# Ordering of the indirect output scatters on the Pool queue

A Trainium2 kernel in raw Bass, reviewed for correctness before it was run.

## The reference

~~~python
import numpy as np
import jax
import jax.numpy as jnp
def _softmax(x, axis=-1):
    return jax.nn.softmax(x, axis=axis)
def _gelu(x):
    return jax.nn.gelu(x, approximate=True)
def _silu(x):
    return jax.nn.silu(x)
def _sigmoid(x):
    return jax.nn.sigmoid(x)
def _layernorm(x, axis=-1, eps=1e-05):
    m = jnp.mean(x, axis=axis, keepdims=True)
    v = jnp.var(x, axis=axis, keepdims=True)
    return (x - m) / jnp.sqrt(v + eps)
def _scatter_add(tgt, idx, src, axis=0):
    return tgt.at[idx].add(src)
def _segment_sum(src, seg, n):
    return jax.ops.segment_sum(src, seg, n)
kernel_name = 'mk_gnn_ffn_d1_gnn_r8_dfbb2b'
def setup_inputs(seed: int=0):
    np.random.seed(seed)
    _w = jnp.asarray
    def _rec_inputs():
        import jax
        import jax.numpy as jnp
        _gk = jax.random.key(seed)
        x = -0.0003713 + 1 * jax.random.normal(jax.random.fold_in(_gk, 1), (6250, 256), jnp.float32)
        src = jax.random.randint(jax.random.fold_in(_gk, 2), (100000,), 0, 6250, jnp.int32)
        dst = jnp.minimum((6250 * jax.random.uniform(jax.random.fold_in(_gk, 3), (100000,)) ** 2.0).astype(jnp.int32), 49999)
        _o = jnp.argsort(dst, stable=True)
        src = src[_o]
        dst = dst[_o]
        return (x, src, dst)
    x, src, dst = _rec_inputs()
    def _L0_gnn_setup():
        import jax, jax.numpy as jnp
        import numpy as np
        N, IN_CH, HEADS, OUT_CH, E = (6250, 256, 4, 64, 100000)
        key = jax.random.key(seed)
        k1, k2, k3, k4, k5 = jax.random.split(key, 5)
        x = jax.random.normal(k1, (N, IN_CH), dtype=jnp.float32)
        edge_index = jax.random.randint(k2, (2, E), 0, N, dtype=jnp.int64)
        bw = float(np.sqrt(6.0 / (IN_CH + HEADS * OUT_CH)))
        ba = float(np.sqrt(6.0 / (HEADS + OUT_CH)))
        weight = jax.random.uniform(k3, (IN_CH, HEADS * OUT_CH), jnp.float32, -bw, bw)
        attn_l = jax.random.uniform(k4, (HEADS, OUT_CH), jnp.float32, -ba, ba)
        attn_r = jax.random.uniform(k5, (HEADS, OUT_CH), jnp.float32, -ba, ba)
        return {'x': x, 'edge_index': edge_index, 'weight': weight, 'attn_l': attn_l, 'attn_r': attn_r}
    _L0_gnn_all = _L0_gnn_setup()
    _L0_gnn_in = {k: v for k, v in _L0_gnn_all.items() if k in ('weight', 'attn_l', 'attn_r')}
    del _L0_gnn_all
    def _L0_ffn_setup():
        import jax, jax.numpy as jnp
        import numpy as np
        NUM_EXPERTS = 8
        TOP_K = 2
        B, S, D = (8, 1024, 256)
        def _moe(tokens, router_w, w1, b1, w2, b2):
            N = tokens.shape[0]
            E = router_w.shape[0]
            logits = tokens.astype(jnp.float32) @ router_w.astype(jnp.float32).T
            probs = jax.nn.softmax(logits, axis=-1)
            rw, re = jax.lax.top_k(probs, TOP_K)
            if TOP_K > 1:
                rw = rw / jnp.maximum(rw.sum(-1, keepdims=True), 1e-12)
            rw = rw.astype(tokens.dtype)
            combine = jnp.zeros((N, E), tokens.dtype).at[jnp.arange(N)[:, None], re].set(rw)
            out = tokens
            for e in range(E):
                h = jax.nn.gelu(tokens @ w1[e] + b1[e], approximate=False)
                y = h @ w2[e] + b2[e]
                out = out + combine[:, e:e + 1] * y
            return out
        key = jax.random.key(seed)
        ks = jax.random.split(key, 4)
        scale = 1.0 / np.sqrt(D).astype(np.float32)
        return {'input_embeddings': jax.random.normal(ks[0], (B, S, D), jnp.float32), 'router_w': jax.random.normal(ks[1], (NUM_EXPERTS, D), jnp.float32) * scale, 'w1': jax.random.normal(ks[2], (NUM_EXPERTS, D, D), jnp.float32) * scale, 'b1': jnp.zeros((NUM_EXPERTS, D), jnp.float32), 'w2': jax.random.normal(ks[3], (NUM_EXPERTS, D, D), jnp.float32) * scale, 'b2': jnp.zeros((NUM_EXPERTS, D), jnp.float32)}
    _L0_ffn_all = _L0_ffn_setup()
    _L0_ffn_in = {k: v for k, v in _L0_ffn_all.items() if k in ('router_w', 'w1', 'b1', 'w2', 'b2')}
    del _L0_ffn_all
    return {'x': x, 'src': src, 'dst': dst, 'L0_gnn_weight': _L0_gnn_in['weight'], 'L0_gnn_attn_l': _L0_gnn_in['attn_l'], 'L0_gnn_attn_r': _L0_gnn_in['attn_r'], 'L0_ffn_router_w': _L0_ffn_in['router_w'], 'L0_ffn_w1': _L0_ffn_in['w1'], 'L0_ffn_b1': _L0_ffn_in['b1'], 'L0_ffn_w2': _L0_ffn_in['w2'], 'L0_ffn_b2': _L0_ffn_in['b2']}
def reference(x, src, dst, L0_gnn_weight, L0_gnn_attn_l, L0_gnn_attn_r, L0_ffn_router_w, L0_ffn_w1, L0_ffn_b1, L0_ffn_w2, L0_ffn_b2):
    import jax
    import jax.numpy as jnp
    def _L0_gnn_ref(x, edge_index, weight, attn_l, attn_r):
        import jax, jax.numpy as jnp
        import numpy as np
        N, IN_CH, HEADS, OUT_CH, E = (6250, 256, 4, 64, 100000)
        heads, out_ch = attn_l.shape
        n = x.shape[0]
        xt = jnp.matmul(x, weight).reshape(-1, heads, out_ch)
        row, col = (edge_index[0], edge_index[1])
        alpha_l = jnp.einsum('ehd,hd->eh', xt[row], attn_l)
        alpha_r = jnp.einsum('ehd,hd->eh', xt[col], attn_r)
        alpha = jax.nn.softmax(jax.nn.leaky_relu(alpha_l + alpha_r, 0.01), axis=1)
        tmp = jnp.einsum('nh,nhd->nd', alpha[:n], xt[col[:n]])
        out = jnp.broadcast_to(tmp[:, None, :], (n, heads, out_ch))
        return out.reshape(n, heads * out_ch)
    def _L0_ffn_ref(input_embeddings, router_w, w1, b1, w2, b2):
        import jax, jax.numpy as jnp
        import numpy as np
        NUM_EXPERTS = 8
        TOP_K = 2
        B, S, D = (8, 1024, 256)
        def _moe(tokens, router_w, w1, b1, w2, b2):
            N = tokens.shape[0]
            E = router_w.shape[0]
            logits = tokens.astype(jnp.float32) @ router_w.astype(jnp.float32).T
            probs = jax.nn.softmax(logits, axis=-1)
            rw, re = jax.lax.top_k(probs, TOP_K)
            if TOP_K > 1:
                rw = rw / jnp.maximum(rw.sum(-1, keepdims=True), 1e-12)
            rw = rw.astype(tokens.dtype)
            combine = jnp.zeros((N, E), tokens.dtype).at[jnp.arange(N)[:, None], re].set(rw)
            out = tokens
            for e in range(E):
                h = jax.nn.gelu(tokens @ w1[e] + b1[e], approximate=False)
                y = h @ w2[e] + b2[e]
                out = out + combine[:, e:e + 1] * y
            return out
        b, s, d = input_embeddings.shape
        tokens = input_embeddings.reshape(b * s, d)
        return _moe(tokens, router_w, w1, b1, w2, b2).reshape(b, s, d)
    edge_index = jnp.stack([src, dst])
    x = x + _L0_gnn_ref(_layernorm(x, axis=-1), edge_index, L0_gnn_weight, L0_gnn_attn_l, L0_gnn_attn_r)
    x = x + _L0_ffn_ref(_layernorm(x, axis=-1)[None], L0_ffn_router_w, L0_ffn_w1, L0_ffn_b1, L0_ffn_w2, L0_ffn_b2)[0]
    return x
_drawn_inputs = setup_inputs
def setup_inputs(seed=0):
    import zlib
    import numpy as np
    out = dict(_drawn_inputs(seed))
    spreads = {'L0_ffn_b1': (0.0, 0.353), 'L0_ffn_b2': (0.0, 0.1)}
    factors = {}
    for name, (base, spread) in spreads.items():
        noise = np.random.default_rng([zlib.crc32(name.encode()), seed]).standard_normal(out[name].shape)
        drawn = base * np.exp(spread * noise) if base else spread * noise
        out[name] = jnp.asarray(drawn.astype(out[name].dtype))
    for name, factor in factors.items():
        out[name] = (out[name] * factor).astype(out[name].dtype)
    return out
~~~

## The kernel before

This version passed the check below.

Parts that the change does not touch are left out, as marked.

~~~python
import itertools
import concourse.bass as bass
from concourse import mybir
from contextlib import ExitStack
N, D, H, C, E = 6250, 256, 4, 64, 8
P = 128
KT = D // P
TILES = -(-N // P)
GT = 7
GROUPS = TILES // GT
LAST = N - (P - 1) * TILES
TAIL = N - (TILES - 1) * P
EPS = 1e-5
SLOPE = 0.01
SPLIT = 64.0
UNSPLIT = 1.0 / (SPLIT * SPLIT)
H_SPLIT = 8.0
H_UNSPLIT = 1.0 / (H_SPLIT * SPLIT)
LOW = -1e30
ROUND = 12582912.0
RSTD, SHIFT, COMB = D, D + 1, D + 2
ROW = D + 2 + E
RING = 2 * GT
PIECES = 2 * E
STAGE = 4
DUMMY = TILES
EXT = D + 2 * H
EARLY = 3
XT_RING = 3
PACE = 5
HEAD_PIECES = 2
VARS = 2 * GT + GT
XPAIRS = -(-GT // 2)
assert HEAD_PIECES + 2 * GROUPS == PIECES
EDGES = 100000
# ... lines 36 to 50 left out
PAIRS = walk()
NP = len(PAIRS)
NEW = [None] + [next(e for e in PAIRS[j] if e not in PAIRS[j - 1]) for j in range(1, NP)]
SEEN = [max((k for k in range(j) if NEW[j] in PAIRS[k]), default=-1) for j in range(1, NP)]
assert len(set(PAIRS)) == NP == E * (E - 1) // 2
EXTRAS = NP - 1
PREPS = EXTRAS + TILES
PICKS = TILES + EXTRAS
ITEMS = [(k, None) for k in range(EXTRAS)] + [(EXTRAS + q, n) for q in range(TILES) for n in range(2)]
ROWS_RING = 16
FIRST_ROWS = 8
X2_RING = 4
SCATTER_LAG = 15
PACK = 4
WORDS = -(-TILES // PACK)
EXTRA_WORDS = -(-EXTRAS // PACK)
LAG = 2
COUPLES = (TILES + 1) // 2
MARKED = (0, 4, 8, 12, 16, 20, 23, 25)
MARKS = len(MARKED) - 1
assert MARKED[-1] == COUPLES
RINGS = 3
WIDE = 96
APART = 16
def build(nc, x, src, dst, weight, attn_l, attn_r, router_w, w1, b1, w2, b2, out):
    fp32, fp16 = mybir.dt.float32, mybir.dt.float16
    i32, u32 = mybir.dt.int32, mybir.dt.uint32
    ALU = mybir.AluOpType
    ACT = mybir.ActivationFunctionType
    X = mybir.AxisListType.X
    ENG = mybir.EngineType
    table = nc.dram_tensor("token_table", (P * TILES, ROW), fp32, kind="Internal").ap()
    ctx = ExitStack()
    with ctx:
        def sb(name, shape, dt=fp32):
            return ctx.enter_context(nc.sbuf_tensor(name, shape, dt))
        def sem(name):
            return ctx.enter_context(nc.semaphore(name))
        def sems(name, n):
            return [sem(f"{name}{i}") for i in range(n)]
        bank = [ctx.enter_context(nc.psum_tensor(f"bank{i}", [P, 512], fp32)) for i in range(8)]
# ... lines 92 to 245 left out
        s_x = sems("x_loaded", 2)
        s_stat = sem("edge_tile_stats")
        s_var = sem("variances_ready")
        s_root = sem("roots_ready")
        s_tr = sem("edge_tile_transposed")
        s_xT = sem("edge_tile_in_sbuf")
        s_proj = sem("edge_tile_projected")
        s_xta = sem("projection_in_sbuf")
        s_shift = sem("scores_shifted")
        s_exp = sem("scores_exp")
        s_prod = sem("projections_weighted")
        s_x1 = sem("x1_ready")
        s_x1tr = sem("x1_transposed")
        s_x1sb = sem("x1_transposed_in_sbuf")
        s_logit = sem("logits_done")
        s_scaled = sem("logits_scaled")
        s_gap = sem("logit_gap")
        s_gapexp = sem("logit_gap_exp")
        s_comb = sem("combine_ready")
        s_store = sems("rows_stored", 2)
        s_hot = sem("pairs_marked")
        s_running = sem("pairs_counted")
        s_rank = sem("ranks_done")
        s_ranked = sem("ranks_read")
        v_e = sem("vector_edge_chain")
        v_r = sem("vector_route_chain")
        v_s = sem("vector_stats_chain")
        s_total = sem("totals_done")
        s_totals_sb = sem("totals_in_sbuf")
        s_start = sem("starts_done")
        s_hotted = sem("lanes_marked")
        s_tiled = sem("tiles_marked")
        s_val_t = sem("tokens_by_column_marked")
        s_val_p = sem("tokens_by_row_marked")
        s_pick = sem("picks_made")
        s_order_t = sem("order_turned_in_sbuf")
        s_picked = sem("orders_picked")
        s_order = sem("order_done")
        s_order_sb = sem("order_in_sbuf")
        s_begun = sem("tiles_begun")
        s_uv = sem("experts_of_tiles")
        s_parts = sem("experts_of_tiles_in_parts")
        s_uv_sb = sem("experts_of_tiles_in_sbuf")
        s_cut = sem("cuts_begun")
        s_cut_n = sem("cuts_counted")
        s_extra = sem("extra_tiles_in_sbuf")
        s_zero = sem("accumulators_zeroed")
        v_o = sem("vector_order_chain")
        v_c = sem("vector_cut_chain")
        s_rows = sems("sorted_rows_gathered", ROWS_RING)
        s_x2_new = sem("extra_rows_normal")
        s_x2 = sem("sorted_rows_normal")
        s_back = sem("sorted_transposed")
        s_sx_hi = sem("sorted_hi")
        s_sx_lo = sem("sorted_lo")
        s_h = sem("first_product_done")
        s_gelu = sem("gelu_done")
        s_hhi = sem("h_hi_ready")
        s_hlo = sem("h_lo_ready")
        s_y = sem("second_product_done")
        s_acc = sem("accumulated")
        s_out = sem("out_stored")
        def at_least(eng, s, count):
            if count > 0:
                eng.wait_ge(s, count)
        class Chain:
            def __init__(self, eng, s):
                self.eng, self.s, self.n = eng, s, 0
            def ready(self):
                at_least(self.eng, self.s, self.n)
            def __call__(self, ins):
                self.n += 1
                return ins.then_inc(self.s, 1)
        def x_rows(ap, g):
            return ap[0:(P - 1) * TILES, :].rearrange("(p t) d -> p t d", t=TILES)[:, g * GT:(g + 1) * GT, :]
        def logit_bank(g):
            return bank[6][:, (g % 2) * 256:(g % 2) * 256 + GT * E].rearrange("p (t e) -> p t e", e=E)
        def logit_wide(g, t):
            return bank[6][:, (g % 2) * 256 + t * E:(g % 2) * 256 + t * E + WIDE]
        rank_bank = bank[7][:, 0:GT * NP].rearrange("p (t n) -> p t n", n=NP)
        def pairs_of_tiles():
            return [(b, min(b + 2, GT)) for b in range(0, GT, 2)]
        def pieces_of(g):
            return range(HEAD_PIECES + 2 * g, HEAD_PIECES + 2 * g + 2)
        def piece(n):
            return n % 2, n // 2
        def load_edges(eng, n, edge):
            eng.dma_start(index[:, n, :], edge[0:P * TILES].rearrange("(p t) -> p t", t=TILES)).then_inc(s_index, 16)
        def last_item(k):
            return k if k < EXTRAS else EXTRAS + 2 * (k - EXTRAS) + 1
        SUMS = {}
        count = 0
        for i, (k, n) in enumerate(ITEMS):
            if i >= LAG:
                count += 1
                SUMS[i - LAG] = count
            if n in (None, 0) and EXTRAS <= k + 2 < PREPS:
                count += 2
        for i in range(len(ITEMS) - LAG, len(ITEMS)):
            count += 1
            SUMS[i] = count
        block = ctx.enter_context(nc.Block())
        @block.sync
        def _(sp):
            load_edges(sp, 0, dst)
            def load_x(g):
                b = g % 2
                at_least(sp, s_x1, g)
                for begin, end in ((0, 112), (112, P - 1)):
                    sp.dma_start(xres[begin:end, b, :, :], x_rows(x, g)[begin:end, :, :]).then_inc(s_x[b], 16)
                own = max(0, min(GT, LAST - g * GT))
                first = (P - 1) * TILES + g * GT
                if own > 0:
                    sp.dma_start(xres[P - 1:P, b, 0:own, :], x[first:first + own, :].rearrange("(p t) d -> p t d", p=1)).then_inc(s_x[b], 16)
                if own < GT:
                    sp.dma_start(xres[P - 1:P, b, own:GT, :], x[0:GT - own, :].rearrange("(p t) d -> p t d", p=1)).then_inc(s_x[b], 16)
            def load_piece(n):
                which, e = piece(n)
                at_least(sp, s_piece_lo, n - STAGE + 1)
                sp.dma_start(stage[:, n % STAGE, :].rearrange("p (k n) -> p k n", k=KT),
                             (w1, w2)[which][e, :, :].rearrange("(k p) n -> p k n", p=P)).then_inc(s_stage[n % STAGE], 16)
            for n in range(HEAD_PIECES):
                load_piece(n)
            sp.wait_ge(s_stat, GT)
            load_x(0)
            for n in pieces_of(0):
                load_piece(n)
            def store(g):
                sp.wait_ge(s_comb, g + 1)
                sp.dma_start(table.rearrange("(p t) c -> p t c", t=TILES)[:, g * GT:(g + 1) * GT, :],
                             row_out[:, g % 2, :, :]).then_inc(s_store[g % 2], 16)
            for g in range(GROUPS):
                if g + 1 < GROUPS:
                    load_x(g + 1)
                if g > 0:
                    store(g - 1)
                if g + 1 < GROUPS:
                    for n in pieces_of(g + 1):
                        load_piece(n)
            store(GROUPS - 1)
        def x_count(g):
            return 16 * sum(2 + (LAST - k * GT > 0) + (LAST - k * GT < GT) for k in range(g % 2, g + 1, 2))
        @block.gpsimd
        def _(pool):
            nc.gpsimd.memset(ident[:], 1.0).then_inc(s_const, 1)
            nc.gpsimd.memset(before[:], 1.0).then_inc(s_const, 1)
            nc.gpsimd.memset(spare[:], 1.0).then_inc(s_const, 1)
            nc.gpsimd.memset(b2_parts[:, :, 0:D], 0.0).then_inc(s_const, 1)
            nc.gpsimd.memset(eights[:], 0.0).then_inc(s_const, 1)
            nc.gpsimd.memset(ones16[:], 1.0).then_inc(s_const, 1)
            pool.wait_ge(s_const, 1)
            nc.gpsimd.affine_select(out=ident[:], in_=ident[:], compare_op=ALU.is_equal, fill=0.0, base=0,
                                    pattern=[[-1, P]], channel_multiplier=1).then_inc(s_const, 1)
            def gather(t):
                at_least(pool, s_stat, t - RING + 1)
                at_least(pool, s_tr, t - RING + 1)
                at_least(pool, s_xta, t - PACE)
                for n in range(2):
                    nc.gpsimd.indirect_dma_start(
                        out=xds[:, t % RING, n, :], out_offset=None, in_=x,
                        in_offset=bass.IndirectOffsetOnAxis(ap=index[:, n, t:t + 1].bitcast(u32), axis=0),
                    ).then_inc(s_gather[t % RING], 16)
            pool.wait_ge(s_index, 16 * 2)
            for t in range(GT):
                gather(t)
                if t == 0:
                    pool.wait_ge(s_const, 2)
                    nc.gpsimd.affine_select(out=before[:], in_=before[:], compare_op=ALU.is_gt, fill=0.0, base=0,
                                            pattern=[[1, P]], channel_multiplier=-1).then_inc(s_const, 1)
                if t == 1:
                    nc.gpsimd.iota(token[:], pattern=[[1, TILES]], base=0, channel_multiplier=TILES,
                                   allow_small_or_imprecise_dtypes=True).then_inc(s_const, 1)
            for t in range(GT, GT + EARLY):
                gather(t)
            for g in range(GROUPS):
                for t in range((g + 1) * GT + EARLY, min((g + 2) * GT + EARLY, TILES)):
                    gather(t)
                if g == 0:
                    nc.gpsimd.iota(iota[:], pattern=[[1, P]], base=0, channel_multiplier=0,
                                   allow_small_or_imprecise_dtypes=True).then_inc(s_const, 1)
                    nc.gpsimd.iota(lanes[:], pattern=[[1, P], [0, 2]], base=0, channel_multiplier=0,
                                   allow_small_or_imprecise_dtypes=True).then_inc(s_const, 1)
                    nc.gpsimd.iota(columns[:], pattern=[[2, COUPLES], [1, 2]], base=0, channel_multiplier=0,
                                   allow_small_or_imprecise_dtypes=True).then_inc(s_const, 1)
                    nc.gpsimd.iota(iota_p[:], pattern=[[1, 1]], base=0, channel_multiplier=1,
                                   allow_small_or_imprecise_dtypes=True).then_inc(s_const, 1)
                    nc.gpsimd.iota(iota_tile[:], pattern=[[P, TILES]], base=0, channel_multiplier=0,
                                   allow_small_or_imprecise_dtypes=True).then_inc(s_const, 1)
            def gather_rows(k):
                column = TILES + k if k < EXTRAS else k - EXTRAS
                if k >= ROWS_RING:
                    pool.wait_ge(s_acc, SUMS[last_item(k - ROWS_RING)])
                elif k >= FIRST_ROWS:
                    pool.wait_ge(s_acc, SUMS[last_item(k - FIRST_ROWS)])
                nc.gpsimd.indirect_dma_start(
                    out=rows[:, k % ROWS_RING, :], out_offset=None, in_=table,
                    in_offset=bass.IndirectOffsetOnAxis(ap=order[:, column:column + 1], axis=0),
                ).then_inc(s_rows[k % ROWS_RING], 16)
            def scatter(q):
                pool.wait_ge(s_acc, SUMS[last_item(EXTRAS + q)])
                at_least(pool, s_out, 16 * q)
                n = TAIL if q == TILES - 1 else P
                nc.gpsimd.indirect_dma_start(
                    out=out, out_offset=bass.IndirectOffsetOnAxis(ap=order[0:n, q:q + 1], axis=0),
                    in_=acc[0:n, q, :], in_offset=None,
                ).then_inc(s_out, 16)
            pool.wait_ge(s_order_sb, 1)
            pool.wait_ge(s_store[0], 16 * ((GROUPS + 1) // 2))
            pool.wait_ge(s_store[1], 16 * (GROUPS // 2))
            for k in range(PREPS):
                gather_rows(k)
                if k - SCATTER_LAG >= EXTRAS:
                    scatter(k - SCATTER_LAG - EXTRAS)
            for q in range(TILES - SCATTER_LAG, TILES):
                scatter(q)
            pool.wait_ge(s_out, 16 * TILES)
        @block.scalar
        def _(act):
            load_edges(act, 1, src)
            act.dma_start(w_raw[:], weight.rearrange("(k p) n -> p k n", p=P)).then_inc(s_w_raw, 16)
            for n, a in ((0, attn_r), (1, attn_l)):
                act.dma_start(attn[:, n, :, :], a.partition_broadcast(P)).then_inc(s_attn, 16)
            act.dma_start(router_in[:], router_w).then_inc(s_small, 16)
            act.dma_start(b1_in[:], b1.rearrange("e (h f) -> (e h) f", h=KT)).then_inc(s_small, 16)
            for part in (0, 32):
                act.dma_start(b2_in[part:part + 1, :, :], b2.rearrange("(o e) d -> o e d", o=1)).then_inc(s_small, 16)
            def piece_hi(n):
                which, e = piece(n)
                act.wait_ge(s_stage[n % STAGE], 16 * (n // STAGE + 1))
                nc.scalar.activation(w_hi[which][:, e, :, :].rearrange("p k n -> p (k n)"), stage[:, n % STAGE, :],
                                     ACT.Copy, scale=SPLIT).then_inc(s_piece_hi, 1)
            def edge_to_sbuf(t):
                act.wait_ge(s_tr, t + 1)
                nc.scalar.copy(xT[:, t % XT_RING, :, :, :].rearrange("p n k c -> p (n k c)"), bank[t % 2][:]).then_inc(s_xT, 1)
            def projection_to_sbuf(t):
                g = t // GT
                act.wait_ge(s_proj, t + 1)
                if t % GT == 0:
                    at_least(act, s_prod, g - 1)
                nc.scalar.copy(xta[:, g % 2, t % GT, :], bank[2 + t % 2][:, 0:EXT]).then_inc(s_xta, 1)
            def edge_exp(g):
                act.wait_ge(s_shift, g + 1)
                nc.scalar.activation(expo[:], shifted[:], ACT.Exp).then_inc(s_exp, 1)
            def x1_to_sbuf(g, n, begin, end):
                act.wait_ge(s_x1tr, g * XPAIRS + n + 1)
                if n == 0:
                    at_least(act, s_logit, g)
                nc.scalar.copy(x1T[:, begin:end, :, :].rearrange("p t k c -> p (t k c)"),
                               bank[4 + (g * XPAIRS + n) % 2][:, 0:(end - begin) * D]).then_inc(s_x1sb, 1)
            def roots(g):
                act.wait_ge(s_var, g + 1)
                only = slice(2 * GT, VARS) if g == GROUPS else slice(0, VARS)
                nc.scalar.activation(root[:, only], var[:, only], ACT.Sqrt).then_inc(s_root, 1)
                nc.scalar.activation(spare[:, 1:2], spare[:, 0:1], ACT.Exp)
            def second_biases():
                act.wait_ge(s_small, 16 * 4)
                act.wait_ge(s_const, 4)
                nc.scalar.activation(b2_hi[32:33, :, :].rearrange("p e d -> p (e d)"), b2_in[32:33, :, :].rearrange("p e d -> p (e d)"),
                                     ACT.Copy, scale=SPLIT).then_inc(s_b2_hi, 1)
                nc.scalar.activation(b2_parts[0:1, :, 0:D], b2_in[0:1, :, :], ACT.Copy, scale=SPLIT)
            def gap_to_exp(g):
                act.wait_ge(s_gap, g + 1)
                nc.scalar.activation(gap_exp[:], gap[:], ACT.Exp).then_inc(s_gapexp, 1)
            ring_end = RING * 2 * D
            x_end = ring_end + 2 * GT * D
            def clear(begin, end):
                nc.scalar.activation(flat_acc[:, begin:end].rearrange("p (n c) -> p n c", c=P),
                                     ident[:].unsqueeze(1).to_broadcast([P, (end - begin) // P, P]), ACT.Copy, scale=0.0).then_inc(s_zero, 1)
            act.wait_ge(s_mid, 1)
            for k in range(KT):
                last = nc.scalar.copy(w_ext[:, k, 0:D], bank[4 + k][:, 0:D])
            last.then_inc(s_mid_sb, 1)
            for n in range(HEAD_PIECES):
                piece_hi(n)
            act.wait_ge(s_const, 3)
            nc.scalar.activation(spare[:, 1:2], spare[:, 0:1], ACT.Sqrt)
            for t in range(GT):
                edge_to_sbuf(t)
                if t == GT - 1:
                    roots(0)
                if t > 0:
                    projection_to_sbuf(t - 1)
            projection_to_sbuf(GT - 1)
            for g in range(GROUPS):
                more = g + 1 < GROUPS
                nxt = (g + 1) * GT
                if more:
                    edge_to_sbuf(nxt)
                if g == 0:
                    edge_exp(g)
                    second_biases()
                if more:
                    edge_to_sbuf(nxt + 1)
                    projection_to_sbuf(nxt)
                else:
                    for n in pieces_of(g):
                        piece_hi(n)
                if g > 0:
                    edge_exp(g)
                if more:
                    edge_to_sbuf(nxt + 2)
                    projection_to_sbuf(nxt + 1)
                if g > 0:
                    gap_to_exp(g - 1)
                nc.scalar.activation(spare[:, 1:2], spare[:, 0:1], ACT.Sqrt)
                if more:
                    for t in range(3, GT - 1):
                        edge_to_sbuf(nxt + t)
                        projection_to_sbuf(nxt + t - 1)
                if more:
                    for n in pieces_of(g):
                        piece_hi(n)
                else:
                    act.wait_ge(s_stat, TILES)
                    clear(0, ring_end // 2)
                for n, (begin, end) in enumerate(pairs_of_tiles()):
                    x1_to_sbuf(g, n, begin, end)
                    if n == 1 and more:
                        edge_to_sbuf(nxt + GT - 1)
                roots(g + 1)
                if more:
                    projection_to_sbuf(nxt + GT - 2)
                    projection_to_sbuf(nxt + GT - 1)
            clear(ring_end // 2, ring_end)
            gap_to_exp(GROUPS - 1)
            clear(ring_end, x_end)
            act.wait_ge(s_comb, GROUPS)
            clear(x_end, (TILES + 1) * D)
            nc.scalar.activation(spare_out[:], iota_p[:, 0:1], ACT.Gelu)
            for m in range(MARKS):
                sl = slice(MARKED[m], MARKED[m + 1])
                act.wait_ge(s_tiled, m + 1)
                nc.scalar.activation(tile_val[:, sl, 0, :, :], tile_hot[:, sl, :, :], ACT.Copy, scale=iota_p[:, 0:1]).then_inc(s_val_p, 1)
            act.wait_ge(s_order, 1)
            nc.scalar.copy(order_t[:], bank[1][0:2 * TILES, 0:P]).then_inc(s_order_t, 1)
            def sorted_normal(k):
                act.wait_ge(s_rows[k % ROWS_RING], 16 * (k // ROWS_RING + 1))
                row = rows[:, k % ROWS_RING, :]
                nc.scalar.activation(x2[:, k % X2_RING, :], row[:, 0:D], ACT.Identity,
                                     bias=row[:, SHIFT:SHIFT + 1], scale=row[:, RSTD:RSTD + 1]).then_inc(s_x2, 1)
            def sorted_hi(k):
                act.wait_ge(s_back, k + 1)
                nc.scalar.activation(x2T[:, k % X2_RING, 0, :], bank[6 + k % 2][:, 0:D], ACT.Copy, scale=SPLIT).then_inc(s_sx_hi, 1)
            def hidden(i, bias_of):
                for f in range(KT):
                    nc.scalar.lower_ap(bias_of(f))
                act.wait_ge(s_h, i + 1)
                for f in range(KT):
                    last = nc.scalar.activation(h32[:, i % RINGS, f * P:(f + 1) * P], bank[i % RINGS][:, f * P:(f + 1) * P], ACT.Gelu,
                                                bias=bias_of(f), scale=UNSPLIT)
                last.then_inc(s_gelu, 1)
            def hidden_hi(i):
                act.wait_ge(s_gelu, i + 1)
                nc.scalar.activation(h_hi[:, i % RINGS, :], h32[:, i % RINGS, :], ACT.Copy, scale=H_SPLIT).then_inc(s_hhi, 1)
            experts = {}
            def load_experts():
                _, words = nc.values_load_multi_w_load_instructions(
                    expert_of[0:1, :], engines=[ENG.Activation], min_val=0, max_val=64 ** PACK - 1,
                    skip_runtime_bounds_check_because="sums of the steps of a walk over the pairs are experts")
                for q in range(TILES):
                    word, at = words[q // PACK], 6 * (q % PACK)
                    experts[q] = [(word >> at) & (E - 1), (word >> (at + 3)) & (E - 1)]
            def name_experts(q):
                experts[q] = [nc.scalar.snap(e) for e in experts[q]]
            for k in range(2):
                sorted_hi(k)
            for i, (k, n) in enumerate(ITEMS):
                q = k - EXTRAS
                if n is None:
                    e = NEW[k + 1]
                    hidden(i, lambda f: b1_col[:, e * KT + f:e * KT + f + 1])
                else:
                    e = experts[q][n]
                    hidden(i, lambda f: b1_col[:, bass.ds(e * KT + f, 1)])
                if n != 1 and k + 2 < PREPS:
                    sorted_hi(k + 2)
                hidden_hi(i)
                if n != 1:
                    if EXTRAS <= k + 3 < PREPS:
                        sorted_normal(k + 3)
                    if k == EXTRAS - 2:
                        act.wait_ge(s_uv_sb, 1)
                        load_experts()
                    if 0 <= q + 1 < TILES:
                        name_experts(q + 1)
        @block.vector
        def _(dve):
            setup = Chain(dve, v_setup)
            nc.vector.memset(centre_off[:], -1.0 / D)
            dve.wait_ge(s_const, 7)
            nc.vector.tensor_scalar(centre[:], ident[:], -1.0 / D, None, ALU.add).then_inc(s_centre, 1)
            nc.vector.memset(one[:], 1.0)
            nc.vector.memset(ones_row[:], 1.0)
            nc.vector.memset(w_left[:, :, H:WIDE], 0.0)
            nc.vector.memset(router_t[:, :, E:WIDE], 0.0)
            nc.vector.memset(var[:], 1.0)
            for e in range(E):
                nc.vector.memset(power2[:, e:e + 1], float(2 ** (E - e)))
            for n, (a, b) in enumerate(PAIRS):
                nc.vector.memset(pair_code[:, n:n + 1], float(2 ** (E - a) + 2 ** (E - b)))
            for n in range(NP):
# ... lines 647 to 731 left out
            def step(g):
# ... lines 733 to 856 left out
                if now:
                    dve.wait_ge(s_x[b], x_count(g))
                    at_least(dve, s_store[b], 16 * (g // 2))
                    edge.ready()
                    nc.vector.tensor_tensor(row_out[:, b, :, 0:D].rearrange("p t (h c) -> p t h c", h=H),
# ... lines 862 to 1029 left out
            def add_rows(k):
                q = k - EXTRAS
                at_least(dve, s_acc, min(sums.n, SUMS[EXTRAS - 1]))
                sums(nc.vector.tensor_tensor(acc[:, q, :], acc[:, q, :], rows[:, k % ROWS_RING, 0:D], ALU.add))
            def add_normal(k):
# ... lines 1035 to 1042 left out
            def accumulate(i):
# ... lines 1044 to 1054 left out
                dve.wait_ge(s_y, i + 1)
                at_least(dve, s_acc, sums.n if n is None else max(SUMS[EXTRAS - 1], last_sum[k - EXTRAS]))
                sums(nc.vector.scalar_tensor_tensor(out=to, in0=bank[RINGS + i % RINGS][:, 0:D], scalar=weight_of, in1=to,
                                                    op0=ALU.mult, op1=ALU.add))
# ... lines 1059 to 1088 left out
        def _(pe):
# ... lines 1090 to 1103 left out
            def project(t):
                pe.wait_ge(s_xT, t + 1)
                at_least(pe, s_xta, t - 1)
                for k in range(KT):
                    nc.tensor.matmul(bank[2 + t % 2][:, 0:D + H], xT[:, t % XT_RING, 0, k, :], w_ext[:, k, :],
# ... lines 1109 to 1123 left out
            def router(g, n, begin, end):
                pe.wait_ge(s_x1sb, g * XPAIRS + n + 1)
                if n == 0:
                    at_least(pe, s_scaled, g - 1)
                for t in range(begin, end):
                    for k in range(KT):
# ... lines 1130 to 1133 left out
            def count_pairs(g):
                pe.wait_ge(s_hot, g + 1)
                at_least(pe, s_ranked, g)
                mine = pair_hot[:, g * GT:(g + 1) * GT, :]
                nc.tensor.matmul(rank_bank.rearrange("p t n -> p (t n)"), before16[:], mine.rearrange("p t n -> p (t n)"),
# ... lines 1139 to 1321 left out
_INS = ['x', 'src', 'dst', 'L0_gnn_weight', 'L0_gnn_attn_l', 'L0_gnn_attn_r', 'L0_ffn_router_w', 'L0_ffn_w1',
        'L0_ffn_b1', 'L0_ffn_w2', 'L0_ffn_b2']
_OUTS = [((N, D), 'float32')]
def kernel(**inputs):
# ... lines 1326 to 1331 left out
    for name in _INS:
        a = _np.ascontiguousarray(inputs[name])
        arrays[f"in_{name}_dram"] = a
        args.append(nc.dram_tensor(f"in_{name}_dram", a.shape, _mybir.dt.from_np(a.dtype), kind="ExternalInput").ap())
    for i, (shape, dtype) in enumerate(_OUTS):
        dt = _mybir.dt.from_np(_np.dtype(dtype))
        args.append(nc.dram_tensor(f"out_{i}_dram", shape, dt, kind="ExternalOutput").ap())
# ... lines 1339 to 1343 left out
~~~

## The change

The last phase writes each finished 128-row tile of `acc` to its token rows in `out` with an indirect DMA. The earlier version held each scatter until every scatter before it had completed. This version lets a scatter start while up to three predecessors are still outstanding, so that DMA completion latency stays off the Pool queue between row gathers. The final wait for all `TILES` scatters is kept.

~~~diff
--- before.py
+++ after.py
@@ -442,9 +442,9 @@
                     in_offset=bass.IndirectOffsetOnAxis(ap=order[:, column:column + 1], axis=0),
                 ).then_inc(s_rows[k % ROWS_RING], 16)
             def scatter(q):
                 pool.wait_ge(s_acc, SUMS[last_item(EXTRAS + q)])
-                at_least(pool, s_out, 16 * q)
+                at_least(pool, s_out, 16 * (q - 3))
                 n = TAIL if q == TILES - 1 else P
                 nc.gpsimd.indirect_dma_start(
                     out=out, out_offset=bass.IndirectOffsetOnAxis(ap=order[0:n, q:q + 1], axis=0),
                     in_=acc[0:n, q, :], in_offset=None,
~~~

## The check

The check is the build for the chip, then a run in the instruction-level simulator with its race detector on. The run must end, and the outputs must be finite and agree with the reference within bounds. The ways it can end:

A. it passes
B. a data race: two accesses to the same memory (SBUF, PSUM or DRAM) that nothing orders, a PSUM bank conflict among them
C. a semaphore race: a wait that different increments can meet, or an increment or clear that is not ordered with a wait and can change what the wait sees
D. deadlock or hang: instructions wait on each other for ever, whether the build finds the cycle, the simulator stops, or the run times out
E. NaN or inf turns up in an output or on the way
F. wrong values: finite, but they differ from the reference by more than the check allows
G. a read of memory that was never written or still holds another tile's data, or an access out of bounds
H. the build refuses the kernel: no space, an operand or instruction that the hardware rules do not allow, or a check of the builder such as low-precision accumulation
I. the chip stops the program with an error

## The review, before the run

**What changes.** `scatter(q)` now runs `at_least(pool, s_out, 16 * (q - 3))`. `at_least` emits nothing for a count of zero or less, so q = 0, 1, 2 and 3 have no wait on `s_out`. From q = 4 the waits are 16, 32, and so on. `TILES` is 49 and `EXTRAS` is 27. The gather loop therefore issues q = 0..33 at k = 42..75, and the tail loop issues q = 34..48. Each scatter is issued once.

**Progress.** Every new wait is weaker than the old one. The total is 49 × 16 = 784, which is what `pool.wait_ge(s_out, 16 * TILES)` asks for. No new cycle of waits can form, and nothing can end before the output has landed.

**Source `acc[0:n, q, :]`.** The Vector engine writes it. `pool.wait_ge(s_acc, SUMS[last_item(EXTRAS + q)])` orders the scatter behind the last sum of tile q. Each q has its own column of `acc`, and that column is not rewritten after its last sum. More scatters in flight do not endanger the source.

**Offsets `order`.** They are written before `s_order_sb` and only read afterwards. Gathers and scatters may share them.

**Gather ring.** `gather_rows` takes its ordering from `s_acc` and the per-slot semaphores `s_rows[k % ROWS_RING]`. None of that depends on `s_out`.

**Shapes and numerics.** The last scatter still uses `TAIL` = 6250 − 48·128 = 106 rows. Operands, dtypes and arithmetic are unchanged. The token rows form a permutation, so the actual rows of different scatters should be disjoint. Any completion order would then leave the same values.

**Destination `out`: the least trusted place.** Every scatter names the whole tensor with `out=out` and picks its rows from `order` at run time. No access pattern shows that two scatters are disjoint. In the old version the `16 * q` wait was the only thing ordering scatter q behind the scatter just before it.

Now take q = 1. Pool waits on `s_acc`, finds no wait on `s_out`, and issues. The `s_acc` increments come from the Vector engine, which does not wait for scatter 0 in any line shown. No path leads from the completion of scatter 0 to the start of scatter 1.

Sharing the Pool queue does not supply that order. The Trainium skill's "DMA: Bandwidth & Descriptors" page says that two DMAs on one queue are unordered in their writes and that only the full completion count orders them. If the detector treats a run-time-indexed write as touching all of `out`, scatters 0 and 1 are two unordered writes to the same DRAM.

The old code hints that it does. `acc` columns are not reused and the final wait takes the full total. The intermediate wait therefore had little to protect except `out`.

**Semaphore `s_out`.** This is a second fault, reached later. At q = 4 the wait is for 16 while scatters 0..3 may all be outstanding, with 64 increments able to arrive. The same page warns that DMAs in flight on one semaphore can mix their partial increments, so a count of 16 does not mean that scatter 0 finished. The wait does not identify a particular scatter. Elsewhere the kernel avoids this with per-slot semaphores (`s_rows`, `s_gather`, `s_stage`, `s_store`). The old `16 * q` avoided it because it always asked for everything issued so far.

**Which comes first.** With whole-tensor treatment of the scatter, the data conflict appears at q = 1, before any `s_out` wait exists. If the detector resolves the real row indices, the writes are disjoint and the ambiguous wait at q = 4 is the first fault. The change passes only if the detector treats one queue as ordered, or is lenient on both points.

Chances: A 13%, B 49%, C 34%, D 1%, E 0.5%, F 1%, G 0.5%, H 0.5%, I 0.5%.

Forecast: B

## The result

The version failed with a semaphore race.

~~~text
SemaphoreRace: Pool (I-752) waits for semaphore $214 out_stored >= 16, which can be met by Pool (I-720) (incremented it to 16) and also by Pool (I-744) (incremented it to 64): on hardware the wait may pass after either.
~~~

## The repair

A later version passed the same check. Against the failing version:

~~~diff
--- before.py
+++ after.py
@@ -54,18 +54,19 @@
 SEEN = [max((k for k in range(j) if NEW[j] in PAIRS[k]), default=-1) for j in range(1, NP)]
 assert len(set(PAIRS)) == NP == E * (E - 1) // 2
 EXTRAS = NP - 1
 PREPS = EXTRAS + TILES
 PICKS = TILES + EXTRAS
 ITEMS = [(k, None) for k in range(EXTRAS)] + [(EXTRAS + q, n) for q in range(TILES) for n in range(2)]
 ROWS_RING = 16
 FIRST_ROWS = 8
 X2_RING = 4
+OUT_RING = 4
 SCATTER_LAG = 15
 PACK = 4
 WORDS = -(-TILES // PACK)
 EXTRA_WORDS = -(-EXTRAS // PACK)
 LAG = 2
 COUPLES = (TILES + 1) // 2
 MARKED = (0, 4, 8, 12, 16, 20, 23, 25)
 MARKS = len(MARKED) - 1
 assert MARKED[-1] == COUPLES
@@ -298,19 +299,19 @@
         s_back = sem("sorted_transposed")
         s_sx_hi = sem("sorted_hi")
         s_sx_lo = sem("sorted_lo")
         s_h = sem("first_product_done")
         s_gelu = sem("gelu_done")
         s_hhi = sem("h_hi_ready")
         s_hlo = sem("h_lo_ready")
         s_y = sem("second_product_done")
         s_acc = sem("accumulated")
-        s_out = sem("out_stored")
+        s_out = sems("out_stored", OUT_RING)
         def at_least(eng, s, count):
             if count > 0:
                 eng.wait_ge(s, count)
         class Chain:
             def __init__(self, eng, s):
                 self.eng, self.s, self.n = eng, s, 0
             def ready(self):
                 at_least(self.eng, self.s, self.n)
             def __call__(self, ins):
@@ -437,34 +438,35 @@
                     pool.wait_ge(s_acc, SUMS[last_item(k - ROWS_RING)])
                 elif k >= FIRST_ROWS:
                     pool.wait_ge(s_acc, SUMS[last_item(k - FIRST_ROWS)])
                 nc.gpsimd.indirect_dma_start(
                     out=rows[:, k % ROWS_RING, :], out_offset=None, in_=table,
                     in_offset=bass.IndirectOffsetOnAxis(ap=order[:, column:column + 1], axis=0),
                 ).then_inc(s_rows[k % ROWS_RING], 16)
             def scatter(q):
                 pool.wait_ge(s_acc, SUMS[last_item(EXTRAS + q)])
-                at_least(pool, s_out, 16 * (q - 3))
+                at_least(pool, s_out[q % OUT_RING], 16 * (q // OUT_RING))
                 n = TAIL if q == TILES - 1 else P
                 nc.gpsimd.indirect_dma_start(
                     out=out, out_offset=bass.IndirectOffsetOnAxis(ap=order[0:n, q:q + 1], axis=0),
                     in_=acc[0:n, q, :], in_offset=None,
-                ).then_inc(s_out, 16)
+                ).then_inc(s_out[q % OUT_RING], 16)
             pool.wait_ge(s_order_sb, 1)
             pool.wait_ge(s_store[0], 16 * ((GROUPS + 1) // 2))
             pool.wait_ge(s_store[1], 16 * (GROUPS // 2))
             for k in range(PREPS):
                 gather_rows(k)
                 if k - SCATTER_LAG >= EXTRAS:
                     scatter(k - SCATTER_LAG - EXTRAS)
             for q in range(TILES - SCATTER_LAG, TILES):
                 scatter(q)
-            pool.wait_ge(s_out, 16 * TILES)
+            for n in range(OUT_RING):
+                pool.wait_ge(s_out[n], 16 * len(range(n, TILES, OUT_RING)))
         @block.scalar
         def _(act):
             load_edges(act, 1, src)
             act.dma_start(w_raw[:], weight.rearrange("(k p) n -> p k n", p=P)).then_inc(s_w_raw, 16)
             for n, a in ((0, attn_r), (1, attn_l)):
                 act.dma_start(attn[:, n, :, :], a.partition_broadcast(P)).then_inc(s_attn, 16)
             act.dma_start(router_in[:], router_w).then_inc(s_small, 16)
             act.dma_start(b1_in[:], b1.rearrange("e (h f) -> (e h) f", h=KT)).then_inc(s_small, 16)
             for part in (0, 32):
~~~

## Which parts matter

Each of these was run through the same check:

- only the part of the repair at lines 63 to 63 (from `SCATTER_LAG = 15`) of the failing version: failed with a semaphore race, as before

## Why

The fault is the pair of lines in `scatter(q)`: `at_least(pool, s_out, 16 * (q - 3))` and `.then_inc(s_out, 16)`. Every scatter raises the one semaphore `out_stored`, and the wait asks for less than the scatters already issued can bring.

The arithmetic is short. `at_least` emits a wait only for a positive count, so q = 0, 1, 2 and 3 have no wait on `s_out`. Four scatters are issued, worth 4 × 16 = 64. The first wait is at q = 4, for 16 × (4 − 3) = 16. It is the only wait on `s_out` for that value, so it is the wait in the message, `out_stored >= 16`.

At that point all four scatters may still be in flight, and no wait orders their completions. The wait was meant to say that scatter 0 had landed. In the simulated run one increment took the semaphore to 16 and another took it to 64. The tool says that either can meet the wait: "on hardware the wait may pass after either". The same excess of 48 recurs at every later q, because 16q has been issued and 16(q − 3) is asked for. The version before asked for `16 * q`, everything issued so far, which only the full set of completions can meet.

The repair gives each of four slots its own semaphore: `s_out = sems("out_stored", OUT_RING)`. Scatter q waits with `at_least(pool, s_out[q % OUT_RING], 16 * (q // OUT_RING))` and increments the same slot. Before scatter q, exactly q // 4 scatters have been issued on that slot, so the count again equals everything issued on that semaphore. For q = 4 the wait is for 16 on slot 0, and only scatter 0 can supply it.

The intended depth is unchanged: at most three predecessors may be outstanding when a scatter is issued. This is a cure and not a silencing, because each wait now names scatter q − 4 and means it.

The final loop splits the old total: slot 0 has 13 scatters (208), the other three have 12 each (192), and the sum is 784 = 16 × 49. The last wait still covers every scatter.

The run of the constant `OUT_RING = 4` alone failed as before, which is expected, since it changes no instruction. The other hunks depend on one another: once `s_out` is a list, the waits and the increment must index it. No run separates them.

The passing run also bears on the question of `out`. After the repair, scatters 0 to 3 still have no wait on any `s_out` slot, and no data race was reported. Whether the detector sees the actual rows, treats the Pool queue as ordered, or applies another rule is not settled. Nor is it settled why the message names only two of the four increments.

## On a chip

The ambiguous wait is real on the chip: the Trainium skill's page "DMA: Bandwidth & Descriptors" says that DMAs in flight on one semaphore can fill each other's count. In the code shown an early pass would probably do no harm to values, because `acc[0:n, q, :]` is not rewritten after its last sum, the scattered rows should be disjoint, and the final wait asks for all 784. That rests on reading the code, part of which is left out; no chip run is shown.

## The review in hindsight

The review found the cause and chose another letter. Its `s_out` paragraph has the failing wait exactly: "At q = 4 the wait is for 16 while scatters 0..3 may all be outstanding, with 64 increments able to arrive." It gave C 34% and forecast B at 49%.

The step that went wrong is the weight given to the case in "With whole-tensor treatment of the scatter, the data conflict appears at q = 1, before any `s_out` wait exists." That sentence is conditional, and the review named the other case next, but the forecast of B leaned on the detector taking a run-time-indexed write as touching all of `out`. The support offered was "The old code hints that it does", which infers a detector rule from the presence of a conservative wait. No line of the kernel shown states that rule.

The review had already reasoned the other way: the token rows form a permutation and the actual rows "should be disjoint". The check is a run, in which the entries of `order` have values.

The semaphore fault needed no such assumption. It follows from 64 issued against 16 asked, however `out` is treated. Weighing a fault proved by counting against one resting on an unknown rule should have put C ahead.

## What to carry to other kernels

When a wait on a shared DMA semaphore is relaxed to let several transfers run ahead, compare the count waited for with the total that can already have been issued on that semaphore. If more can have been issued than is asked for, the wait by itself names no particular transfer. To keep several in flight, give each slot of a ring its own semaphore, check that every wait asks for everything that can have been issued on it, and split the final wait so that the totals still add up. Whether the transfers now in flight together touch the same memory must be checked separately.
